# A change to a kernel

A Trainium2 kernel in raw Bass. Each change is traced through the code before it is run; then its result is given, and at the end why.

## The inputs

From the reference program:

~~~python
kernel_name = 'mk_flamingo_gated_d1_seqx_r8_75d11d'
~~~

The reference program's inputs, by name, type and shape:

~~~text
x: float32 [4, 512, 128]
ctx_1024: float32 [4, 77, 128]
mask_BxS2_bk0: bool [4, 77]
g_xattn: float32 [1]
g_ffn: float32 [1]
L0_xattn_W_Q: float32 [128, 128]
L0_xattn_b_Q: float32 [128]
L0_xattn_W_K: float32 [128, 128]
L0_xattn_b_K: float32 [128]
L0_xattn_W_V: float32 [128, 128]
L0_xattn_b_V: float32 [128]
L0_xattn_W_O: float32 [128, 128]
L0_xattn_b_O: float32 [128]
L0_ffn_Wr: float32 [128, 8]
L0_ffn_Wg: float32 [8, 128, 64]
L0_ffn_Wu: float32 [8, 128, 64]
L0_ffn_Wd: float32 [8, 64, 128]
L0_ffn_Sg: float32 [128, 128]
L0_ffn_Su: float32 [128, 128]
L0_ffn_Sd: float32 [128, 128]
L0_ffn_expert_bias: float32 [8]
~~~

## The kernel

This version passes the check below. Parts that the changes do not touch are left out, as marked.

~~~python
from contextlib import ExitStack
import concourse.bass as bass
from concourse import mybir
F32 = mybir.dt.float32
F32R = mybir.dt.float32r
U8 = mybir.dt.uint8
ALU = mybir.AluOpType
ACT = mybir.ActivationFunctionType
AX = mybir.AxisListType
P = 128
B = 4
S = 512
D = 128
NT = S // P
H = 16
DH = D // H
LK = 77
G = 4
HG = H // G
GR = HG * DH
TERMS = 3
KR = TERMS * GR
MR = 2 * HG
GK = HG * LK
HALF = 2 * GK
NC = 5
CH = 2 * NC
GS = 436
E = 8
FE = 64
EC = E * FE // P
FC = EC + 1
EPS = 1e-5
QB = 3
PR = 4
HR = 4
LAG = 2
CHUNKS = CH * B
FFN = FC * B
MAXIMA = G * NT
MAX_RUNS = [(MAXIMA // 2, 0, [3, 3, 2]), (0, 3, [3, 3, 3, 3, 2, 2]), (0, 10, [3, 3, 2, 2, 2, 2, 2]), (0, 20, [3, 3, 2, 2, 2, 2, 2])]
def chunk_rows(c):
    return min(P, HALF - P * c)
def kx_parts(half, c):
    parts = []
    if P * c < GK:
        parts.append((2 * half, 2 * half * GS + P * c))
    if P * c + chunk_rows(c) > GK:
        parts.append((2 * half + 1, 2 * half * GS + P + P * c))
    return parts
STEP = {
    "ln1_stats": [None, None, 0, 7], "ln1_apply": [None, None, 1, 9],
    "t1": [None, None, 2, 12], "xnt": [None, None, 2, 12], "q": [None, None, 3, 13],
    "qh": [None, None, 3, 13], "ql": [None, None, 4, 14],
    "k": [None, None, 4, 14], "kx": [None, 1, 5, 15], "v": [None, 3, 6, 16], "vr": [0, 4, 7, 17],
    "split_max": [2, 8, 16, 26], "mt": [3, 8, 17, 27],
    "inverse0": [7, 17, 27, 37], "normalise0": [8, 18, 28, 38], "inverse1": [12, 22, 32, None], "normalise1": [13, 23, 33, 42],
    "project": [14, 24, 34, 44], "residual": [15, 25, 35, 45], "ln2": [17, 27, 37, 46], "t2": [18, 28, 38, 47],
    "x2h": [18, 28, 38, 47], "x2l": [19, 29, 39, 47], "logits": [20, 30, 40, 48], "sum": [21, 31, 41, 48], "pick": [21, 31, 44, 49],
    "weights": [24, 34, 47, 52], "rt": [26, 36, 49, 54],
    "indicator": [8, 18],
    "wo": [1], "bo": [3], "bias": [4],
}
KX_BESIDE = [None, 4, 1, 1]
def due(stage, step):
    return [b for b, at in enumerate(STEP[stage]) if at == step]
def max_due(step):
    pairs = []
    for b, (before, start, run) in enumerate(MAX_RUNS):
        if start <= step < start + len(run):
            done = before + sum(run[:step - start])
            pairs += [(b, n) for n in range(done, done + run[step - start])]
    return pairs
def repeats_due(step):
    return [(b, i) for b in range(B) for i in range(3) if STEP["vr"][b] is not None and STEP["vr"][b] + i == step]
def drain_order():
    order = [("k", 0)] + [("mx", 0, n) for n in range(MAXIMA // 2)] + [("first_mt",), ("k", 1), ("v", 0)]
    for step in range(CHUNKS + FFN):
        if step >= CHUNKS:
            order.append(("up", step - CHUNKS))
        order += [("mx", b, n) for b, n in max_due(step)]
        for stage in ("mt", "k", "v"):
            order += [(stage, b) for b in due(stage, step)]
        order += [("vr", b, i) for b, i in repeats_due(step)]
        order += [("rt", b) for b in due("rt", step)]
    return order
DRAIN = {use: n for n, use in enumerate(drain_order())}
CHUNK_ORDER = [FC - 1] + list(range(EC))
def build(nc, x, ctx, mask, mask_t, g_att, g_ffn, w_q, b_q, b_qx, w_k, b_k, w_v, b_v, w_o, b_o,
          w_r, w_g, w_u, w_d, s_g, s_u, s_d, e_bias, out):
    with ExitStack() as stack:
        def sb(name, shape, dt=F32):
            return stack.enter_context(nc.sbuf_tensor(name, shape, dt))
        def ps(name):
            return stack.enter_context(nc.psum_tensor(name, [P, 512], F32))
        def sem(name):
            return stack.enter_context(nc.semaphore(name))
        X = sb("X", [P, B, NT, D])
        XR = sb("XR", [P, B, NT, D])
        CTX = sb("CTX", [LK, B, D])
        MASK8 = sb("MASK8", [LK, B, LK], U8); MASKT = sb("MASKT", [LK, B], U8)
        WQ = sb("WQ", [D, D]); WK = sb("WK", [D, D]); WV = sb("WV", [D, D]); WO = sb("WO", [D, D])
        BQ = sb("BQ", [D, 1]); BV = sb("BV", [D, 1]); BO = sb("BO", [P, D])
        BK = sb("BK", [KR, G]); BQX = sb("BQX", [KR, G])
        GATES = sb("GATES", [P, 2]); TG = sb("TG", [P, 2])
        WR = sb("WR", [D, E]); EB = sb("EB", [P, E])
        WGU = sb("WGU", [D, 2, FC * P])
        WD = sb("WD", [P, FC, D])
        ID = sb("ID", [P, P])
        NEG_HALF = sb("NEG_HALF", [P, NT]); EULER = sb("EULER", [P, NT])
        RANK = sb("RANK", [P, E])
        WKX = sb("WKX", [D, G, TERMS, GR])
        WOG = sb("WOG", [D, D])
        BVB = sb("BVB", [D, P])
        BIAS = sb("BIAS", [P, D])
        SEL = sb("SEL", [LK, 3, LK], F32R)
        BD = sb("BD", [P, NC, H // 2, DH])
        MK = sb("MK", [KR, HG])
        MI = sb("MI", [P, HG])
        MIH = sb("MIH", [H, H // 2])
        SELE0 = sb("SELE0", [2 * E, E])
        SELE = sb("SELE", [2 * E, E, FE], F32R)
        WGUH = sb("WGUH", [D, 2, FC * P], F32R); WGUL = sb("WGUL", [D, 2, FC * P], F32R)
        WRX = sb("WRX", [D, 2, E], F32R)
        WDG = sb("WDG", [P, FC, D])
        INV = sb("INV", [LK, B, LK]); RV = sb("RV", [LK, B])
        NV = sb("NV", [LK, B]); NV1 = sb("NV1", [LK, B]); RNV = sb("RNV", [LK, B])
        VC = sb("VC", [LK, B]); ALLM = sb("ALLM", [LK, B]); VE = sb("VE", [LK, B])
        AI = sb("AI", [LK, B, 2, LK])
        CT = sb("CT", [D, B, 2, LK])
        ST1 = sb("ST1", [P, B, NT, 6]); MV1 = sb("MV1", [P, B, NT, 2])
        VE1 = sb("VE1", [P, B, NT]); RS1 = sb("RS1", [P, B, NT])
        XN = sb("XN", [P, 2, NT, D]); XNT = sb("XNT", [D, 2, S])
        QH = sb("QH", [D, 2, S], F32R); QL = sb("QL", [D, 2, S], F32R)
        QX = sb("QX", [KR + MR, QB, G, S], F32R)
        KF = sb("KF", [KR, 2, G, LK]); KS = sb("KS", [KR, 2, G, LK], F32R)
        KX = sb("KX", [KR + MR, QB, G * GS], F32R)
        VF = sb("VF", [LK, 2, 2, D // 2])
        VRH = sb("VRH", [LK, 2, 4, D // 2], F32R); VRL = sb("VRL", [LK, 2, 2, D // 2], F32R)
        VBD = sb("VBD", [P, QB, NC, 2, P])
        MX = sb("MX", [P, B, NT, H])
        MHL = sb("MHL", [P, B, NT, G, 2, HG], F32R)
        MT = sb("MT", [2 * H, 2, S], F32R)
        PROB = sb("PROB", [P, PR, S])
        LD = sb("LD", [P, S]); RD = sb("RD", [P, S])
        AT = sb("AT", [D, S])
# ... lines 147 to 150 left out
        WQX = PROB[:, 0, 0:TERMS * D].rearrange("p (g j r) -> p g j r", g=G, j=TERMS)
        LG = sb("LG", [P, B, NT, E]); LG2 = sb("LG2", [P, B, NT, E])
        EQ = sb("EQ", [P, B, 2, NT, E]); CA = sb("CA", [P, B, 2, NT, E]); OH = sb("OH", [P, B, 2, NT, E])
        M12 = sb("M12", [P, B, 2, NT]); RK = sb("RK", [P, B, 2, NT])
        DM = sb("DM", [P, B, NT]); EX = sb("EX", [P, B, NT]); SM = sb("SM", [P, B, NT])
        W1 = sb("W1", [P, B, NT]); W2 = sb("W2", [P, B, NT])
        RA = sb("RA", [P, B, NT, E]); RB = sb("RB", [P, B, NT, E]); RW = sb("RW", [P, B, NT, E])
        RHL = sb("RHL", [P, B, NT, 2, E], F32R)
        RWT = sb("RWT", [2 * E, B, S], F32R)
        MT0, IND = RWT[:, B - 2:B], X2L[0:H].rearrange("p b s -> p (b s)")[:, S:S + HALF]
        AR = sb("AR", [P, 2, S])
        SL, HID, OUT = XNT, PROB, XN
# ... lines 163 to 172 left out
        d_q = [sem(f"d_q{b}") for b in range(B)]
# ... lines 174 to 180 left out
        prep = sem("prep")
        var1_ready = sem("var1_ready"); xn_ready = sem("xn_ready"); ql_ready = sem("ql_ready")
        ct_ready = sem("ct_ready"); ks_ready = sem("ks_ready"); vr_ready = sem("vr_ready")
        vbd_ready = sem("vbd_ready"); mhl_ready = sem("mhl_ready");
# ... lines 185 to 189 left out
        ar_ready = sem("ar_ready"); out_ready = sem("out_ready")
        wqx_ready = sem("wqx_ready"); q0h_ready = sem("q0h_ready"); q0l_ready = sem("q0l_ready")
        ct_done = sem("ct_done"); q0_done = sem("q0_done")
        tanh_ready = sem("tanh_ready"); ind_ready = sem("ind_ready")
        xnt_ready = sem("xnt_ready"); qh_ready = sem("qh_ready"); kx_ready = sem("kx_ready")
        exp_ready = sem("exp_ready"); ln_ready = sem("ln_ready"); rd_ready = sem("rd_ready")
        x2h_ready = sem("x2h_ready"); silu_ready = sem("silu_ready")
# ... lines 197 to 200 left out
        gate_done = sem("gate_done"); rw_done = sem("rw_done"); y_chunk = sem("y_chunk"); y_done = sem("y_done")
        PREP_MK, PREP_MI, PREP_MIH, PREP_SELE0, PREP_SEL, PREP_SELE, PREP_AI, PREP_AI2, PREP_WO, PREP_BVB = range(1, 11)
        CONST_ID, CONST_PAD, CONST_BD, CONST_RANK = 1, 2, 4, 5
        Q0_BANK = [sring[0], sring[1], acc[0], acc[1]]
        block = stack.enter_context(nc.Block())
        def tok(ap, b):
            return ap.rearrange("b (p t) d -> b p t d", t=NT)[b]
        def col(ap):
            return ap.rearrange("(p o) -> p o", o=1)
        def on_all(ap, n):
            return ap.rearrange("(o k) -> o k", o=1).to_broadcast([n, ap.shape[0]])
        @block.sync
        def _(sp):
            sp.dma_start(X[:, 0], tok(x, 0)).then_inc(d_x[0], 16)
            sp.dma_start(MASK8[:], mask.rearrange("(o b) k -> o b k", o=1).to_broadcast([LK, B, LK])).then_inc(d_mask, 16)
            sp.dma_start(MASKT[:], mask_t).then_inc(d_mask, 16)
            sp.dma_start(CTX[:], ctx.rearrange("b k d -> k b d")).then_inc(d_ctx, 16)
            sp.dma_start(X[:, 1], tok(x, 1)).then_inc(d_x[1], 16)
            sp.dma_start(WV[:], w_v).then_inc(d_wv, 16)
            sp.dma_start(BQ[:], col(b_q)).then_inc(d_bq1, 16)
            sp.dma_start(X[:, 2], tok(x, 2)).then_inc(d_x[2], 16)
            sp.dma_start(X[:, 3], tok(x, 3)).then_inc(d_x[3], 16)
            def send_q(b):
                if b >= QB:
                    sp.wait_ge(s_done, CH * (b - QB + 1))
                sp.wait_ge(qh_ready, b)
                sp.wait_ge(ql_ready, b)
                for g in range(G):
                    rows = slice(GR * g, GR * g + GR)
                    for term, src in enumerate((QH, QH, QL)):
                        sp.dma_start(QX[GR * term:GR * term + GR, b % QB, g, :].bitcast(F32),
                                     src[rows, b % 2, :].bitcast(F32)).then_inc(d_q[b], 16)
            def send_max(b):
                if b >= QB:
                    sp.wait_ge(s_done, CH * (b - QB + 1))
                sp.wait_ge(drained, DRAIN[("mt", b)] + 1)
                for g in range(G):
                    sp.dma_start(QX[KR:KR + MR, b % QB, g, :].bitcast(F32),
                                 MT[MR * g:MR * g + MR, b % 2, :].bitcast(F32)).then_inc(d_m[b], 16)
            sp.dma_start(WGU[:, 0, 0:EC * P].rearrange("d (e f) -> d e f", e=E), w_g.rearrange("e d f -> d e f")).then_inc(d_ffn, 16)
            sp.dma_start(WGU[:, 1, 0:EC * P].rearrange("d (e f) -> d e f", e=E), w_u.rearrange("e d f -> d e f")).then_inc(d_ffn, 16)
            sp.dma_start(WGU[:, 0, EC * P:], s_g).then_inc(d_ffn, 16)
            sp.dma_start(WGU[:, 1, EC * P:], s_u).then_inc(d_ffn, 16)
            sp.dma_start(WD[:, 0:EC, :], w_d.rearrange("(c e) f d -> (e f) c d", c=EC)).then_inc(d_ffn, 16)
            sp.dma_start(WD[:, EC, :], s_d).then_inc(d_ffn, 16)
            sp.dma_start(WR[:], w_r).then_inc(d_ffn, 16)
            send_q(1)
            for now in range(CHUNKS):
                for b in due("q", now):
                    send_q(b)
                for b in due("mt", now):
                    if b > 0:
                        send_max(b)
            for b in range(B):
                sp.wait_ge(out_ready, b + 1)
                sp.dma_start(tok(out, b), OUT[:, b % 2]).then_inc(d_out[b], 16)
            for b in range(B):
                sp.wait_ge(d_out[b], 16)
        @block.gpsimd
        def _(pool):
            steps = [0]
            def step(ins):
                steps[0] += 1
                ins.then_inc(pool_step, 1)
                pool.wait_ge(pool_step, steps[0])
# ... lines 266 to 269 left out
            step(pool.memset(EULER[:], 2.718281828459045))
            for term in range(TERMS):
                pool.dma_start(BK[GR * term:GR * term + GR, :], b_k).then_inc(d_bk, 16)
            def rstd(mv, ve, rs, b, ready):
                step(pool.tensor_scalar(ve[:, b], mv[:, b, :, 1], EPS, None, ALU.add))
                pool.tensor_tensor(rs[:, b], ve[:, b], NEG_HALF[:], ALU.pow).then_inc(ready, 1)
# ... lines 276 to 297 left out
            def residual_bias(b):
                pool.wait_ge(d_x[b], 16)
                pool.wait_ge(bias_ready, 1)
                pool.tensor_tensor(XR[:, b], X[:, b], BIAS[:].unsqueeze(1).to_broadcast([P, NT, D]), ALU.add).then_inc(xb_ready, 1)
# ... lines 302 to 325 left out
        def _(act):
# ... lines 327 to 329 left out
            for term in range(TERMS):
                act.dma_start(BQX[GR * term:GR * term + GR, :], b_qx).then_inc(d_bq, 16)
            def repeated(wx, w):
                return act.activation(wx, w[:].rearrange("p (g r) -> p g r", g=G).unsqueeze(2).to_broadcast([D, G, TERMS, GR]), ACT.Copy)
# ... lines 334 to 336 left out
            repeated(WKX[:], WK).then_inc(wqx_ready, 1)
            def xnt(b):
                act.wait_ge(t1_done, b + 1)
                if b == 2:
                    act.wait_ge(q0_done, G)
                if b == 3:
                    act.wait_ge(q_done, 1)
                act.activation(XNT[:, b % 2], pre[:], ACT.Copy).then_inc(xnt_ready, 1)
            def qh(b):
                act.wait_ge(q_done, b)
                if b >= 3:
                    act.wait_ge(d_q[b - 2], 16 * TERMS * G)
                act.activation(QH[:, b % 2], pre[:], ACT.Identity, bias=BQ[:]).then_inc(qh_ready, 1)
            def first_context(pair):
                act.wait_ge(ct_done, pair + 1)
                act.activation(CT[:, 2 * pair:2 * pair + 2].rearrange("p b a k -> p (b a k)"), post[:, 0:4 * LK], ACT.Copy).then_inc(ct_ready, 1)
            def first_queries(g):
                act.wait_ge(q0_done, g + 1)
                act.activation(QX[0:KR, 0, g], Q0_BANK[g][0:KR, :], ACT.Identity, bias=BQX[:, g:g + 1]).then_inc(q0h_ready, 1)
            def indicator(s):
                act.activation(KX[KR:KR + MR, s].rearrange("p (g c) -> p g c", g=G)[:, :, 0:GK]
                               .rearrange("p g (h k) -> p g h k", h=HG),
                               MI[KR:KR + MR, :].unsqueeze(1).unsqueeze(3).to_broadcast([MR, G, HG, LK]),
                               ACT.Copy).then_inc(ind_ready, 1)
            def kx(b, heads=range(HG)):
                act.wait_ge(ks_ready, b + 1)
                if b >= QB:
                    act.wait_ge(s_done, CH * (b - QB + 1))
                for h in heads:
                    act.activation(KX[0:KR, b % QB].rearrange("p (g c) -> p g c", g=G)[:, :, LK * h:LK * h + LK],
                                   KS[:, b % 2].bitcast(F32), ACT.Copy, scale=MK[:, h:h + 1]).then_inc(kx_ready, 1)
            def exp(n):
                rows = chunk_rows(n % NC)
                act.wait_ge(s_done, n + 1)
                if n >= PR:
                    act.wait_ge(pv_done, n - PR + 1)
                act.activation(PROB[0:rows, n % PR], sring[n % 2][0:rows, :], ACT.Exp, scale=DH ** -0.5).then_inc(exp_ready, 1)
            def inverse(b, half):
                n = 2 * b + half
                num, den = (slice(0, 64), slice(64, P)) if half == 0 else (slice(64, P), slice(0, 64))
                act.wait_ge(pv_done, NC * (n + 1))
                act.activation(LD[num], acc[n % 2][den, :], ACT.Ln).then_inc(ln_ready, 1)
                act.wait_ge(ln_ready, n + 1)
                if n >= 2:
                    act.wait_ge(at_ready, n - 1)
                act.activation(RD[num], LD[num], ACT.Exp, scale=-1.0).then_inc(rd_ready, 1)
            def x2h(b):
                act.wait_ge(t2_done, b + 1)
                act.activation(X2H[:, b], post[:], ACT.Copy).then_inc(x2h_ready, 1)
            xnt(0)
            act.wait_ge(d_bq, 48)
            first_queries(0)
            first_context(0)
            first_queries(1)
            kx(0)
            first_queries(2)
            first_queries(3)
            xnt(1)
            act.wait_ge(d_bq1, 16)
            qh(1)
            act.wait_ge(prep, PREP_MIH)
            act.activation(IND.rearrange("p (h k) -> p h k", k=LK), MIH[:].unsqueeze(2).to_broadcast([H, H // 2, LK]), ACT.Copy).then_inc(ind_ready, 1)
            indicator(1)
            first_context(1)
            act.wait_ge(d_gate, 32)
            act.activation(TG[:], GATES[:], ACT.Tanh).then_inc(tanh_ready, 1)
            nc.scalar.preload_act_table_set("natural_log_exp_and_others")
            def silu(n):
                act.wait_ge(gate_done, n + 1)
                if n >= 2:
                    act.wait_ge(drained, DRAIN[("up", n - 2)] + 1)
                act.activation(SL[:, n % 2], sring[n % 2][:], ACT.Silu).then_inc(silu_ready, 1)
            for now in range(CHUNKS + FFN):
                if now < CHUNKS:
                    exp(now)
                else:
                    silu(now - CHUNKS)
                for half in range(2):
                    for b in due(f"inverse{half}", now):
                        inverse(b, half)
                for b in due("xnt", now):
                    xnt(b)
                for b in due("qh", now):
                    qh(b)
                for b in range(1, B):
                    if 0 <= now - STEP["kx"][b] < HG // KX_BESIDE[b]:
                        first = KX_BESIDE[b] * (now - STEP["kx"][b])
                        kx(b, range(first, first + KX_BESIDE[b]))
# ... lines 425 to 429 left out
        def _(v):
            steps = [0]
            def step(ins):
                steps[0] += 1
                ins.then_inc(dve, 1)
                v.wait_ge(dve, steps[0])
            def mark(ins):
                steps[0] += 1
                ins.then_inc(dve, 1)
                return steps[0]
            def stats(src, st, mv, b, ready):
                for t in range(NT):
                    m = mark(v.bn_stats(st[:, b, t], src[:, b, t]))
                v.wait_ge(dve, m)
                for t in range(NT):
                    last = v.bn_aggr(mv[:, b, t], st[:, b, t])
                    if t < NT - 1:
                        mark(last)
                last.then_inc(ready, 1)
            def ln1_stats(b):
                v.wait_ge(d_x[b], 16)
                stats(X, ST1, MV1, b, var1_ready)
            def ln1_apply(b):
                v.wait_ge(rs1_ready, b + 1)
                if b >= 2:
                    v.wait_ge(t1_done, b - 1)
                for t in range(NT):
                    v.tensor_scalar(XN[:, b % 2, t], X[:, b, t], MV1[:, b, t, 0:1], RS1[:, b, t:t + 1],
                                    ALU.subtract, ALU.mult).then_inc(xn_ready, 1)
            def ql(b):
                v.wait_ge(q_done, b)
                v.wait_ge(qh_ready, b)
                if b >= 3:
                    v.wait_ge(d_q[b - 2], 16 * TERMS * G)
                v.scalar_tensor_tensor(QL[:, b % 2], pre[:], BQ[:], QH[:, b % 2].bitcast(F32), ALU.add, ALU.subtract).then_inc(ql_ready, 1)
            def first_queries(g):
                lo = slice(2 * GR, KR)
                v.wait_ge(q0h_ready, g + 1)
                v.scalar_tensor_tensor(QX[lo, 0, g], Q0_BANK[g][lo, :], BQX[lo, g:g + 1], QX[lo, 0, g].bitcast(F32),
                                       ALU.add, ALU.subtract).then_inc(q0l_ready, 1)
            def full(use):
                v.wait_ge(filled, DRAIN[use] + 1)
                return dring[DRAIN[use] % 2]
            def keys_k(b):
                bank = full(("k", b))
                v.tensor_tensor(KF[:, b % 2], bank[0:KR, 0:GK].rearrange("p (g k) -> p g k", g=G),
                                BK[:].unsqueeze(2).to_broadcast([KR, G, LK]), ALU.add).then_inc(drained, 1)
                v.wait_ge(drained, DRAIN[("k", b)] + 1)
                if b >= 2:
                    v.wait_ge(kx_ready, HG * (b - 1))
                step(v.tensor_copy(KS[:, b % 2], KF[:, b % 2]))
                lo = slice(GR, 2 * GR)
                v.tensor_tensor(KS[lo, b % 2], KF[lo, b % 2], KS[lo, b % 2].bitcast(F32), ALU.subtract).then_inc(ks_ready, 1)
            def keys_v(b):
                bank = full(("v", b))
                v.tensor_scalar(VF[:, b % 2], bank[0:LK, 0:D].rearrange("p (a c) -> p a c", a=2), VE[:, b:b + 1], None, ALU.mult).then_inc(drained, 1)
                v.wait_ge(drained, DRAIN[("v", b)] + 1)
                if b >= 2:
                    v.wait_ge(filled, DRAIN[("vr", b - 2, 2)] + 1)
                mark(v.tensor_copy(VRH[:, b % 2, 0:4:3], VF[:, b % 2]))
                step(v.tensor_copy(VRH[:, b % 2, 1:3], VE[:, b:b + 1].unsqueeze(2).to_broadcast([LK, 2, D // 2])))
                v.tensor_tensor(VRL[:, b % 2], VF[:, b % 2], VRH[:, b % 2, 0:4:3].bitcast(F32), ALU.subtract).then_inc(vr_ready, 1)
            def keys_vr(b, i):
# ... lines 493 to 496 left out
                v.tensor_tensor(VBD[:, b % QB, first:last].rearrange("p c a (t n) -> p c (a t) n", t=2),
                                bank[:, 0:(last - first) * 2 * P].rearrange("p (c q n) -> p c q n", q=4, n=P // 2),
                                BD[:, first:last].rearrange("p c h d -> p c (h d)").unsqueeze(2).to_broadcast([P, last - first, 4, P // 2]),
                                ALU.mult).then_inc(drained, 1)
            def maximum(b, n):
                bank = full(("mx", b, n))
                g, t = n // NT, n % NT
                v.tensor_reduce(MX[:, b, t, HG * g:HG * g + HG], bank[:, 0:GK].rearrange("p (h k) -> p h k", k=LK), AX.X, ALU.max).then_inc(drained, 1)
            def split_max(b):
                v.wait_ge(drained, DRAIN[("mx", b, MAXIMA - 1)] + 1)
                mx = MX[:, b].rearrange("p t (g r) -> p (t g) r", g=G)
                hl = MHL[:, b].rearrange("p t g m r -> p (t g) m r")
                step(v.tensor_scalar(hl[:, :, 0, :], mx, -1.0, None, ALU.mult))
                v.scalar_tensor_tensor(hl[:, :, 1, :], mx, -1.0, hl[:, :, 0, :].bitcast(F32), ALU.mult, ALU.subtract).then_inc(mhl_ready, 1)
            def split_first_max(half):
                v.wait_ge(drained, DRAIN[("mx", 0, MAXIMA // 2 * (half + 1) - 1)] + 1)
                groups = range(G // 2 * half, G // 2 * (half + 1))
                for g in groups:
                    m = mark(v.tensor_scalar(MHL[:, 0, :, g, 0], MX[:, 0, :, HG * g:HG * g + HG], -1.0, None, ALU.mult))
                v.wait_ge(dve, m)
                for g in groups:
                    v.scalar_tensor_tensor(MHL[:, 0, :, g, 1], MX[:, 0, :, HG * g:HG * g + HG], -1.0, MHL[:, 0, :, g, 0].bitcast(F32),
                                           ALU.mult, ALU.subtract).then_inc(mhl_ready, 1)
            def first_max_rows(half):
                bank = full(("mt", 0) if half else ("first_mt",))
                v.tensor_copy(MT0[:, half], bank[0:H, :]).then_inc(drained, 1)
            def max_rows(b):
                bank = full(("mt", b))
                if b == 3:
                    v.wait_ge(d_m[1], 16 * G)
                v.tensor_copy(MT[:, b % 2], bank[0:2 * H, :]).then_inc(drained, 1)
            def normalise(b, half):
                n = 2 * b + half
                num, den = (slice(0, 64), slice(64, P)) if half == 0 else (slice(64, P), slice(0, 64))
                if n < 2 * B - 1:
                    v.wait_ge(rd_ready, n + 1)
                else:
                    v.wait_ge(pv_done, NC * (n + 1))
                    v.wait_ge(at_ready, n - 1)
                    step(v.reciprocal(RD[num], acc[n % 2][den, :]))
                if b >= 1:
                    v.wait_ge(o_done, b)
                v.tensor_tensor(AT[num], acc[n % 2][num, :], RD[num], ALU.mult).then_inc(at_ready, 1)
            def residual(b):
                v.wait_ge(o_done, b + 1)
                v.wait_ge(xb_ready, b + 1)
                v.tensor_tensor(XR[:, b].rearrange("p t d -> p (t d)"), post[:], XR[:, b].rearrange("p t d -> p (t d)"), ALU.add).then_inc(x1_ready, 1)
                v.wait_ge(x1_ready, b + 1)
                stats(XR, ST2, MV2, b, var2_ready)
            def ln2_apply(b):
                v.wait_ge(rs2_ready, b + 1)
                if b >= 1:
                    v.wait_ge(t2_done, b)
                for t in range(NT):
                    v.tensor_scalar(XN2[:, t], XR[:, b, t], MV2[:, b, t, 0:1], RS2[:, b, t:t + 1],
                                    ALU.subtract, ALU.mult).then_inc(xn2_ready, 1)
            def x2l(b):
                v.wait_ge(x2h_ready, b + 1)
                v.tensor_tensor(X2L[:, b], post[:], X2H[:, b].bitcast(F32), ALU.subtract).then_inc(x2l_ready, 1)
            def over_experts(a):
                return a.unsqueeze(2).to_broadcast([P, NT, E])
            def over_tiles(a):
                return a.unsqueeze(1).to_broadcast([P, NT, E])
            def pick(b, k, logits):
                step(v.tensor_reduce(M12[:, b, k], logits, AX.X, ALU.max))
                step(v.tensor_tensor(EQ[:, b, k], logits, over_experts(M12[:, b, k]), ALU.is_equal))
                step(v.tensor_tensor(CA[:, b, k], EQ[:, b, k], over_tiles(RANK[:]), ALU.mult))
                step(v.tensor_reduce(RK[:, b, k], CA[:, b, k], AX.X, ALU.max))
                step(v.tensor_tensor(OH[:, b, k], over_tiles(RANK[:]), over_experts(RK[:, b, k]), ALU.is_equal))
            def logit_sum(b):
                v.wait_ge(lg_done, b + 1)
                v.tensor_reduce(LG2[:, b], post[:, 0:NT * 2 * E].rearrange("p (t m e) -> p t e m", t=NT, m=2), AX.X, ALU.add).then_inc(lg_ready, 1)
            def route_pick(b):
                v.wait_ge(lg_ready, b + 1)
                v.wait_ge(const_ready, CONST_RANK)
                step(v.tensor_tensor(LG[:, b], LG2[:, b], over_tiles(EB[:]), ALU.add))
                pick(b, 0, LG[:, b])
                step(v.scalar_tensor_tensor(LG2[:, b], OH[:, b, 0], -3.0e38, LG[:, b], ALU.mult, ALU.add))
                pick(b, 1, LG2[:, b])
                v.tensor_tensor(DM[:, b], M12[:, b, 1], M12[:, b, 0], ALU.subtract).then_inc(dm_ready, 1)
            def route_weights(b):
                v.wait_ge(ex_ready, b + 1)
                step(v.tensor_scalar(SM[:, b], EX[:, b], 1.0, None, ALU.add))
                step(v.reciprocal(W1[:, b], SM[:, b]))
                step(v.tensor_tensor(W2[:, b], EX[:, b], W1[:, b], ALU.mult))
                mark(v.tensor_tensor(RA[:, b], OH[:, b, 0], over_experts(W1[:, b]), ALU.mult))
                step(v.tensor_tensor(RB[:, b], OH[:, b, 1], over_experts(W2[:, b]), ALU.mult))
                step(v.tensor_tensor(RW[:, b], RA[:, b], RB[:, b], ALU.add))
                step(v.tensor_copy(RHL[:, b, :, 0], RW[:, b]))
                v.tensor_tensor(RHL[:, b, :, 1], RW[:, b], RHL[:, b, :, 0].bitcast(F32), ALU.subtract).then_inc(rhl_ready, 1)
            def finish_rows(b):
                v.wait_ge(y_done, b + 1)
                if b >= 2:
                    v.wait_ge(d_out[b - 2], 16)
                bank = y_bank[b % 2]
                v.tensor_tensor(OUT[:, b % 2].rearrange("p t d -> p (t d)"), bank[:], XR[:, b].rearrange("p t d -> p (t d)"), ALU.add).then_inc(out_ready, 1)
            v.wait_ge(const_ready, CONST_ID)
            v.tensor_reduce(MK[:], ID[0:KR, 0:KR].rearrange("p (j h d) -> p h j d", j=TERMS, h=HG), AX.XY, ALU.add).then_inc(prep, 1)
            v.tensor_reduce(MI[KR:KR + MR], ID[KR:KR + MR, KR:KR + MR].rearrange("p (j h) -> p h j", h=HG), AX.X, ALU.add).then_inc(prep, 1)
            v.tensor_reduce(MIH[:].rearrange("p (g h) -> p g h", h=HG), ID[0:H, 0:H].rearrange("p (g j h) -> p g h j", h=HG, j=2), AX.X, ALU.add).then_inc(prep, 1)
            v.tensor_reduce(SELE0[:], ID[0:2 * E, 0:2 * E].rearrange("p (j e) -> p e j", j=2), AX.X, ALU.add).then_inc(prep, 1)
            v.tensor_copy(SEL[:], ID[0:LK, 0:LK].unsqueeze(1).to_broadcast([LK, 3, LK])).then_inc(prep, 1)
            v.wait_ge(prep, PREP_SELE0)
            v.tensor_copy(SELE[:], SELE0[:].unsqueeze(2).to_broadcast([2 * E, E, FE])).then_inc(prep, 1)
            ln1_stats(0)
            v.wait_ge(d_mask, 32)
# ... lines 603 to 613 left out
            def mixing(b0, b1):
                for b in range(b0, b1):
                    mark_a = mark(v.scalar_tensor_tensor(AI[:, b, 0], ID[0:LK, 0:LK], VC[:, b:b + 1], ID[0:LK, 0:LK], ALU.mult, ALU.mult))
                v.wait_ge(dve, mark_a)
                for b in range(b0, b1):
                    last = v.scalar_tensor_tensor(AI[:, b, 0], INV[:, b], RV[:, b:b + 1], AI[:, b, 0], ALU.mult, ALU.add)
                    if b < b1 - 1:
                        mark(last)
                last.then_inc(prep, 1)
            mixing(0, 2)
            ln1_stats(1)
            mixing(2, B)
            mark(v.tensor_tensor(VE[:], VC[:], ALLM[:], ALU.add))
            first_queries(0)
            ln1_apply(1)
            v.wait_ge(d_bk, 48)
            keys_k(0)
            first_queries(1)
            for n in range(MAXIMA // 2):
                maximum(0, n)
            split_first_max(0)
            first_queries(2)
            first_max_rows(0)
            first_queries(3)
            keys_k(1)
            keys_v(0)
            ql(1)
            v.wait_ge(const_ready, CONST_BD)
            def hidden(n):
                c, b = CHUNK_ORDER[n % FC], n // FC
                bank = full(("up", n))
                if n < HR:
                    v.wait_ge(pv_done, CHUNKS - HR + n + 1)
                elif (n - HR) % FC < FC - 1:
                    v.wait_ge(y_chunk, (n - HR) - (n - HR) // FC + 1)
                else:
                    v.wait_ge(y_done, (n - HR) // FC + 1)
                v.wait_ge(silu_ready, n + 1)
                if c == FC - 1:
                    v.tensor_tensor(HID[:, n % HR], SL[:, n % 2], bank[:], ALU.mult).then_inc(drained, 1)
                else:
                    v.wait_ge(rw_done, EC * b + c + 1)
                    v.tensor_tensor(AR[:, n % 2], SL[:, n % 2], rw_bank[:], ALU.mult).then_inc(ar_ready, 1)
                    v.wait_ge(ar_ready, EC * b + c + 1)
                    v.tensor_tensor(HID[:, n % HR], AR[:, n % 2], bank[:], ALU.mult).then_inc(drained, 1)
            for now in range(CHUNKS + FFN):
                if now >= CHUNKS:
                    hidden(now - CHUNKS)
                for half in range(2):
                    for b in due(f"normalise{half}", now):
                        normalise(b, half)
                for b, n in max_due(now):
                    maximum(b, n)
                for b in due("split_max", now):
                    if b == 0:
                        split_first_max(1)
                    else:
                        split_max(b)
                for b in due("ql", now):
                    ql(b)
                for _ in due("wo", now):
                    v.wait_ge(tanh_ready, 1)
                    v.wait_ge(d_att, 64)
                    v.tensor_scalar(WOG[:], WO[:], TG[:, 0:1], None, ALU.mult).then_inc(prep, 1)
                    v.tensor_copy(BVB[:], BV[:].to_broadcast([D, P])).then_inc(prep, 1)
                for _ in due("bias", now):
                    v.wait_ge(bo_done, 1)
                    v.scalar_tensor_tensor(BIAS[:], BO[:], TG[:, 0:1], post[:, 0:D], ALU.mult, ALU.add).then_inc(bias_ready, 1)
                for b in due("mt", now):
                    if b == 0:
                        first_max_rows(1)
                    else:
                        max_rows(b)
                for b in due("k", now):
# ... lines 688 to 698 left out
                for b in due("ln1_stats", now):
                    ln1_stats(b)
                for b in due("ln1_apply", now):
                    ln1_apply(b)
                for b in due("sum", now):
                    logit_sum(b)
                for b in due("pick", now):
                    route_pick(b)
                for b in due("weights", now):
                    route_weights(b)
                for b in due("rt", now):
                    v.tensor_copy(RWT[:, b], full(("rt", b))[0:2 * E, :]).then_inc(drained, 1)
                if now > CHUNKS + FC and (now - CHUNKS) % FC == LAG:
                    finish_rows((now - CHUNKS) // FC - 1)
            finish_rows(B - 1)
        @block.tensor
        def _(pe):
            def drained_bank(use):
                n = DRAIN[use]
                if n >= 2:
                    pe.wait_ge(drained, n - 1)
                return dring[n % 2]
            def t1(b):
                pe.wait_ge(xn_ready, NT * (b + 1))
                if b == 1:
                    pe.wait_ge(xnt_ready, 1)
                if b >= 2:
                    pe.wait_ge(qh_ready, b - 1)
                    pe.wait_ge(ql_ready, b - 1)
                for t in range(NT):
                    last = pe.transpose(pre[:, P * t:P * t + P], XN[:, b % 2, t], ID[:])
                last.then_inc(t1_done, 1)
            def q(b):
                pe.wait_ge(xnt_ready, b + 1)
                pe.matmul(pre[:], WQ[:], XNT[:, b % 2], start=True, stop=True).then_inc(q_done, 1)
            def context(pair):
                if pair > 0:
                    pe.wait_ge(ct_ready, pair)
                for b in (2 * pair, 2 * pair + 1):
                    at = 2 * LK * (b - 2 * pair)
                    last = pe.matmul(post[:, at:at + 2 * LK], CTX[:, b], AI[:, b].rearrange("p a k -> p (a k)"), start=True, stop=True)
                last.then_inc(ct_done, 1)
            def first_queries(g):
                pe.matmul(Q0_BANK[g][0:KR, :], WQX[:, g].rearrange("p j r -> p (j r)"), XNT[:, 0], start=True, stop=True).then_inc(q0_done, 1)
            def keys_k(b):
                bank = drained_bank(("k", b))
                pe.wait_ge(ct_ready, b // 2 + 1)
                for g in range(G):
                    last = pe.matmul(bank[0:KR, LK * g:LK * g + LK], WKX[:, g].rearrange("p a r -> p (a r)"), CT[:, b, 0],
                                     start=True, stop=True)
                last.then_inc(filled, 1)
            def keys_v(b):
                bank = drained_bank(("v", b))
                pe.matmul(bank[0:LK, 0:D], CT[:, b, 1], WV[:], start=True, stop=True).then_inc(filled, 1)
            def keys_vr(b, i):
                bank = drained_bank(("vr", b, i))
                pe.wait_ge(vr_ready, b + 1)
                sel = SEL[:].rearrange("p a k -> p (a k)")
                for c in range(2 * i, min(2 * i + 2, NC)):
                    at = P * c % LK
                    both = bank[:, 2 * P * (c - 2 * i):2 * P * (c - 2 * i + 1)]
                    pe.matmul(both, sel[:, at:at + P], VRH[:, b % 2].rearrange("p a n -> p (a n)"), start=True, stop=False)
                    last = pe.matmul(both.rearrange("p (q n) -> p q n", q=4)[:, 0:4:3], sel[:, at:at + P], VRL[:, b % 2],
                                     start=False, stop=True)
                last.then_inc(filled, 1)
            def maximum(b, n):
                bank = drained_bank(("mx", b, n))
                g, t = n // NT, n % NT
                pe.matmul(bank[:, 0:GK], QX[0:KR, b % QB, g, P * t:P * t + P], KX[0:KR, b % QB, GS * g:GS * g + GK],
                          start=True, stop=True).then_inc(filled, 1)
            def first_max_rows(half):
                bank = drained_bank(("mt", 0) if half else ("first_mt",))
                pe.wait_ge(mhl_ready, G // 2 * (half + 1))
                for t in range(NT):
                    rows = MHL[:, 0, t, G // 2 * half:G // 2 * (half + 1)].rearrange("p g m r -> p (g m r)")
                    last = pe.transpose(bank[0:H, P * t:P * t + P], rows.bitcast(F32), ID[:])
                last.then_inc(filled, 1)
            def max_rows(b):
                bank = drained_bank(("mt", b))
                pe.wait_ge(mhl_ready, G + b)
                for t in range(NT):
                    last = pe.transpose(bank[0:2 * H, P * t:P * t + P], MHL[:, b, t].rearrange("p g m r -> p (g m r)").bitcast(F32), ID[:])
                last.then_inc(filled, 1)
            def scores(n):
                b, i = n // CH, n % CH
                half, c = i // NC, i % NC
                rows = chunk_rows(c)
                if n >= 2:
                    pe.wait_ge(exp_ready, n - 1)
                parts = kx_parts(half, c)
                depth = KR if b == 0 else KR + MR
                for k, (g, at) in enumerate(parts):
                    last = pe.matmul(sring[n % 2][0:rows, :], KX[0:depth, b % QB, at:at + rows], QX[0:depth, b % QB, g],
                                     start=(k == 0), stop=(b > 0 and k == len(parts) - 1))
                if b == 0:
                    if c == 0:
                        pe.wait_ge(drained, DRAIN[("mt", 0) if half else ("first_mt",)] + 1)
                    last = pe.matmul(sring[n % 2][0:rows, :], IND[:, P * c:P * c + rows], MT0[:, half], start=False, stop=True)
                last.then_inc(s_done, 1)
            def weigh(n):
                b, i = n // CH, n % CH
                half, c = i // NC, i % NC
                rows = chunk_rows(c)
                if c == 0 and 2 * b + half >= 2:
                    pe.wait_ge(at_ready, 2 * b + half - 1)
                pe.wait_ge(exp_ready, n + 1)
                last = pe.matmul(acc[(2 * b + half) % 2][:], VBD[0:rows, b % QB, c, half], PROB[0:rows, n % PR],
                                 start=(c == 0), stop=(c == NC - 1))
                last.then_inc(pv_done, 1)
            def project(b):
                pe.wait_ge(at_ready, 2 * b + 2)
                pe.wait_ge(*((lg_ready, b) if b >= 1 else (bias_ready, 1)))
                for t in range(NT):
                    last = pe.matmul(post[:, D * t:D * t + D], AT[:, P * t:P * t + P], WOG[:], start=True, stop=True)
                last.then_inc(o_done, 1)
            def t2(b):
                pe.wait_ge(xn2_ready, NT * (b + 1))
                for t in range(NT):
                    last = pe.transpose(post[:, P * t:P * t + P], XN2[:, t], ID[:])
                last.then_inc(t2_done, 1)
# ... lines 819 to 828 left out
            def routing_rows(b):
                pe.wait_ge(rhl_ready, b + 1)
                bank = drained_bank(("rt", b))
                for t in range(NT):
                    last = pe.transpose(bank[0:2 * E, P * t:P * t + P], RHL[:, b, t].rearrange("p m e -> p (m e)").bitcast(F32), ID[:])
                last.then_inc(filled, 1)
            def split_product(bank, w, c, b, done):
                at = slice(P * c, P * c + P)
                for k, (wt, xt) in enumerate(((WGUH, X2H), (WGUH, X2L), (WGUL, X2H))):
                    last = pe.matmul(bank[:], wt[:, w, at], xt[:, b], start=(k == 0), stop=(k == 2))
                last.then_inc(done, 1)
            def gate_up(n):
                b, c = n // FC, CHUNK_ORDER[n % FC]
                if n < 2:
                    pe.wait_ge(exp_ready, CH * B - 1 + n)
                else:
                    pe.wait_ge(silu_ready, n - 1)
                split_product(sring[n % 2], 0, c, b, gate_done)
                split_product(drained_bank(("up", n)), 1, c, b, filled)
                if c < EC:
                    m = EC * b + c
                    if m >= 1:
                        pe.wait_ge(ar_ready, m)
                    else:
                        pe.wait_ge(at_ready, 2 * B - 1)
                    pe.wait_ge(drained, DRAIN[("rt", b)] + 1)
                    pe.matmul(rw_bank[:], SELE[:, 2 * c:2 * c + 2].rearrange("p e f -> p (e f)"), RWT[:, b], start=True, stop=True).then_inc(rw_done, 1)
            def down(n):
                b, k = n // FC, n % FC
                c = CHUNK_ORDER[k]
                bank = y_bank[b % 2]
                pe.wait_ge(drained, DRAIN[("up", n)] + 1)
                if k == 0 and b == 0:
                    pe.wait_ge(wffn_ready, 5)
                if k == 0 and b == 1:
                    pe.wait_ge(at_ready, 2 * B)
                if k == 0 and b >= 2:
                    pe.wait_ge(out_ready, b - 1)
                for t in range(NT):
                    last = pe.matmul(bank[:, D * t:D * t + D], HID[:, n % HR, P * t:P * t + P], WDG[:, c],
                                     start=(k == 0 and t == 0), stop=(k == FC - 1 and t == NT - 1), skip_group_check=True)
                last.then_inc(y_done if k == FC - 1 else y_chunk, 1)
            pe.wait_ge(const_ready, CONST_ID)
            t1(0)
            pe.wait_ge(wqx_ready, 1)
            pe.wait_ge(xnt_ready, 1)
            first_queries(0)
            pe.wait_ge(d_ctx, 16)
            pe.wait_ge(prep, PREP_AI)
            context(0)
            first_queries(1)
            pe.wait_ge(wqx_ready, 2)
            keys_k(0)
            first_queries(2)
            first_queries(3)
            t1(1)
            pe.wait_ge(kx_ready, HG)
            for n in range(MAXIMA // 2):
                if n % NT == 0:
                    pe.wait_ge(q0l_ready, n // NT + 1)
                maximum(0, n)
                if n == NT:
                    pe.wait_ge(prep, PREP_AI2)
                    context(1)
                    q(1)
            first_max_rows(0)
            keys_k(1)
            pe.wait_ge(d_wv, 16)
            keys_v(0)
            pe.wait_ge(const_ready, CONST_PAD)
            for now in range(CHUNKS + FFN + LAG):
                if now < CHUNKS:
                    if now % CH == 0:
                        pe.wait_ge(ind_ready, now // CH + 1)
                        if now > 0:
                            pe.wait_ge(d_m[now // CH], 16 * G)
                    scores(now)
                elif now < CHUNKS + FFN:
                    if now == CHUNKS:
                        pe.wait_ge(wffn_ready, 4)
                    gate_up(now - CHUNKS)
                for b, n in max_due(now):
                    if b == 0 and n % NT == 0:
                        pe.wait_ge(q0l_ready, n // NT + 1)
                    if b > 0 and n == 0:
                        pe.wait_ge(kx_ready, HG * (b + 1))
                        pe.wait_ge(d_q[b], 16 * TERMS * G)
                    maximum(b, n)
                for b in due("t1", now):
                    t1(b)
                for b in due("q", now):
                    q(b)
                for _ in due("bo", now):
                    pe.wait_ge(prep, PREP_BVB)
                    pe.wait_ge(ct_ready, 2)
                    pe.matmul(post[:, 0:D], BVB[:], WOG[:], start=True, stop=True).then_inc(bo_done, 1)
                for b in due("project", now):
                    project(b)
                for b in due("t2", now):
                    t2(b)
                for b in due("mt", now):
                    if b == 0:
                        first_max_rows(1)
                    else:
                        max_rows(b)
                for b in due("k", now):
                    keys_k(b)
                for b in due("v", now):
                    keys_v(b)
                for b in due("logits", now):
                    logits(b)
                for b, i in repeats_due(now):
                    keys_vr(b, i)
                for b in due("rt", now):
                    routing_rows(b)
                if LAG <= now < CHUNKS + LAG:
                    weigh(now - LAG)
                elif now >= CHUNKS + LAG:
                    down(now - CHUNKS - LAG)
def kernel(**inputs):
    import numpy as np
    import concourse.bacc as bacc
    from concourse.bass_utils import run_bass_kernel_spmd
    names = ["x", "ctx_1024", "mask_BxS2_bk0", "g_xattn", "g_ffn",
             "L0_xattn_W_Q", "L0_xattn_b_Q", "L0_xattn_W_K", "L0_xattn_b_K", "L0_xattn_W_V", "L0_xattn_b_V",
             "L0_xattn_W_O", "L0_xattn_b_O", "L0_ffn_Wr", "L0_ffn_Wg", "L0_ffn_Wu", "L0_ffn_Wd",
             "L0_ffn_Sg", "L0_ffn_Su", "L0_ffn_Sd", "L0_ffn_expert_bias"]
    nc = bacc.Bacc("TRN2", target_bir_lowering=False, num_devices=1)
    arrays, args = {}, []
    for name in names:
        a = np.ascontiguousarray(inputs[name])
        if name == "L0_xattn_b_K":
            a = np.ascontiguousarray(a.reshape(G, GR).T)
        views = [a]
        if name == "mask_BxS2_bk0":
            views.append(np.ascontiguousarray(a.T))
        if name == "L0_xattn_b_Q":
            views.append(np.ascontiguousarray(a.reshape(G, GR).T))
        for i, a in enumerate(views):
            arrays[f"in{i}_{name}"] = a
            args.append(nc.dram_tensor(f"in{i}_{name}", a.shape, mybir.dt.from_np(a.dtype), kind="ExternalInput").ap())
    result = nc.dram_tensor("out_0", (B, S, D), F32, kind="ExternalOutput").ap()
    build(nc, *args, result)
    return run_bass_kernel_spmd(nc, [arrays], core_ids=[0]).results[0]["out_0"]
~~~

## The check

Each version is built for the chip and then run in the instruction-level simulator with its race detector on. The run must end, and the outputs must be finite and agree with the reference within bounds. A version can fail by a data race, a semaphore race, a deadlock, NaN or inf, wrong values, a read of memory that it has not written, or a refusal by the build. The simulator fills memory that was never written with NaN and refuses most reads of bytes that still belong to an earlier tile.

## Change 1, to the kernel above

~~~diff
--- before.py
+++ after.py
@@ -70,7 +70,7 @@
         if start <= step < start + len(run):
             done = before + sum(run[:step - start])
             pairs += [(b, n) for n in range(done, done + run[step - start])]
-    return pairs
+    return pairs[:(len(pairs) + 1) // 2], pairs[(len(pairs) + 1) // 2:]
 def repeats_due(step):
     return [(b, i) for b in range(B) for i in range(3) if STEP["vr"][b] is not None and STEP["vr"][b] + i == step]
 def drain_order():
@@ -78,11 +78,13 @@
     for step in range(CHUNKS + FFN):
         if step >= CHUNKS:
             order.append(("up", step - CHUNKS))
-        order += [("mx", b, n) for b, n in max_due(step)]
+        early, late = max_due(step)
+        order += [("mx", b, n) for b, n in early]
         for stage in ("mt", "k", "v"):
             order += [(stage, b) for b in due(stage, step)]
         order += [("vr", b, i) for b, i in repeats_due(step)]
         order += [("rt", b) for b in due("rt", step)]
+        order += [("mx", b, n) for b, n in late]
     return order
 DRAIN = {use: n for n, use in enumerate(drain_order())}
 CHUNK_ORDER = [FC - 1] + list(range(EC))
@@ -224,10 +226,11 @@
                 if b >= QB:
                     sp.wait_ge(s_done, CH * (b - QB + 1))
                 sp.wait_ge(qh_ready, b)
-                sp.wait_ge(ql_ready, b)
-                for g in range(G):
-                    rows = slice(GR * g, GR * g + GR)
-                    for term, src in enumerate((QH, QH, QL)):
+                for term, src in enumerate((QH, QH, QL)):
+                    if src is QL:
+                        sp.wait_ge(ql_ready, b)
+                    for g in range(G):
+                        rows = slice(GR * g, GR * g + GR)
                         sp.dma_start(QX[GR * term:GR * term + GR, b % QB, g, :].bitcast(F32),
                                      src[rows, b % 2, :].bitcast(F32)).then_inc(d_q[b], 16)
             def send_max(b):
@@ -388,12 +391,12 @@
             first_queries(0)
             first_context(0)
             first_queries(1)
+            xnt(1)
             kx(0)
+            act.wait_ge(d_bq1, 16)
+            qh(1)
             first_queries(2)
             first_queries(3)
-            xnt(1)
-            act.wait_ge(d_bq1, 16)
-            qh(1)
             act.wait_ge(prep, PREP_MIH)
             act.activation(IND.rearrange("p (h k) -> p h k", k=LK), MIH[:].unsqueeze(2).to_broadcast([H, H // 2, LK]), ACT.Copy).then_inc(ind_ready, 1)
             indicator(1)
@@ -631,13 +634,14 @@
             first_queries(1)
             for n in range(MAXIMA // 2):
                 maximum(0, n)
+                if n == 1:
+                    ql(1)
             split_first_max(0)
             first_queries(2)
             first_max_rows(0)
             first_queries(3)
             keys_k(1)
             keys_v(0)
-            ql(1)
             v.wait_ge(const_ready, CONST_BD)
             def hidden(n):
                 c, b = CHUNK_ORDER[n % FC], n // FC
@@ -662,7 +666,8 @@
                 for half in range(2):
                     for b in due(f"normalise{half}", now):
                         normalise(b, half)
-                for b, n in max_due(now):
+                early, late = max_due(now)
+                for b, n in early:
                     maximum(b, n)
                 for b in due("split_max", now):
                     if b == 0:
@@ -708,6 +713,8 @@
                     route_weights(b)
                 for b in due("rt", now):
                     v.tensor_copy(RWT[:, b], full(("rt", b))[0:2 * E, :]).then_inc(drained, 1)
+                for b, n in late:
+                    maximum(b, n)
                 if now > CHUNKS + FC and (now - CHUNKS) % FC == LAG:
                     finish_rows((now - CHUNKS) // FC - 1)
             finish_rows(B - 1)
@@ -764,6 +771,11 @@
             def maximum(b, n):
                 bank = drained_bank(("mx", b, n))
                 g, t = n // NT, n % NT
+                if b == 0 and t == 0:
+                    pe.wait_ge(q0l_ready, g + 1)
+                if b > 0 and n == 0:
+                    pe.wait_ge(kx_ready, HG * (b + 1))
+                    pe.wait_ge(d_q[b], 16 * TERMS * G)
                 pe.matmul(bank[:, 0:GK], QX[0:KR, b % QB, g, P * t:P * t + P], KX[0:KR, b % QB, GS * g:GS * g + GK],
                           start=True, stop=True).then_inc(filled, 1)
             def first_max_rows(half):
@@ -879,18 +891,15 @@
             first_queries(1)
             pe.wait_ge(wqx_ready, 2)
             keys_k(0)
+            t1(1)
             first_queries(2)
+            q(1)
             first_queries(3)
-            t1(1)
             pe.wait_ge(kx_ready, HG)
             for n in range(MAXIMA // 2):
-                if n % NT == 0:
-                    pe.wait_ge(q0l_ready, n // NT + 1)
                 maximum(0, n)
-                if n == NT:
-                    pe.wait_ge(prep, PREP_AI2)
-                    context(1)
-                    q(1)
+            pe.wait_ge(prep, PREP_AI2)
+            context(1)
             first_max_rows(0)
             keys_k(1)
             pe.wait_ge(d_wv, 16)
@@ -907,12 +916,8 @@
                     if now == CHUNKS:
                         pe.wait_ge(wffn_ready, 4)
                     gate_up(now - CHUNKS)
-                for b, n in max_due(now):
-                    if b == 0 and n % NT == 0:
-                        pe.wait_ge(q0l_ready, n // NT + 1)
-                    if b > 0 and n == 0:
-                        pe.wait_ge(kx_ready, HG * (b + 1))
-                        pe.wait_ge(d_q[b], 16 * TERMS * G)
+                early, late = max_due(now) if now < CHUNKS else ([], [])
+                for b, n in early:
                     maximum(b, n)
                 for b in due("t1", now):
                     t1(b)
@@ -945,6 +950,8 @@
                     weigh(now - LAG)
                 elif now >= CHUNKS + LAG:
                     down(now - CHUNKS - LAG)
+                for b, n in late:
+                    maximum(b, n)
 def kernel(**inputs):
     import numpy as np
     import concourse.bacc as bacc
~~~

### Trace

1. The hunks, in diff order.
 - `max_due` returns a pair of lists, early and late halves.
 - `drain_order` puts late ("mx") entries after ("rt"), renumbering `DRAIN` and the `dring` banks.
 - `send_q` sends QH rows before waiting for `ql_ready` and sends QL last; `d_q[b]` is still incremented.
 - ACT prologue: `xnt(1)` goes before `kx(0)`, and `qh(1)` before `first_queries(2)`.
 - DVE prologue: `ql(1)` moves to just after `maximum(0, 1)`.
 - DVE loop: early maxima stay at the old place; late ones follow the "rt" copy.
 - PE `maximum` now holds the waits on `q0l_ready`, `kx_ready` and `d_q`.
 - PE prologue: `t1(1)` and `q(1)` are earlier, and `context(1)` comes after the eight maxima.
 - PE loop: early maxima at the old place, late ones after `weigh` or `down`.

2. Does every caller handle the pair? The drain order, the DVE loop and the PE loop all unpack it. PE uses `([], [])` from `CHUNKS` on. The last run starts at 20 and has 7 entries, so it ends at step 26, below `CHUNKS` = 40, and nothing is lost. Names are assigned before use on every trip.

3. Do the new drain numbers agree among the printed uses? MAXIMA = 16. The prologue gives k0 = 0, mx0..mx7 = 1..8, first_mt = 9, k1 = 10, v0 = 11. Step 0 has mx8, 9, 10: early 8 and 9 take 12 and 13, vr(0,0) takes 14, late mx10 takes 15. Step 1: mx11 = 16, mx12 = 17, vr(0,1) = 18, mx13 = 19. Step 2 has only (0,14) and (0,15), because batch 1 starts at 3: mx14 = 20, vr(0,2) = 21, mx15 = 22. PE issues late maxima after `routing_rows` and DVE after the rt copy, so both follow the list. The body of DVE `keys_vr` is partly left out; its printed end drains once with `.then_inc(drained, 1)`.

4. `send_q(1)`: can a QL row leave before it is written? The loop reaches `src is QL` only on its third term and waits `ql_ready >= 1` there. The first two terms read QH behind `qh_ready >= 1`. The count stays 3 * 4 DMAs, 192, matching `16 * TERMS * G`. Destination rows are disjoint by term and g. This closes.

5. Prologue order on PE and ACT: is there a cycle? PE does `keys_k(0)` after `ct_ready >= 1`, which ACT's `first_context(0)` supplies. Then `t1(1)` needs `xn_ready >= 8`; DVE's `ln1_apply(1)` follows `first_queries(0)`, whose `q0h_ready >= 1` comes from ACT's first activation. ACT `xnt(1)` waits `t1_done >= 2`, and PE `q(1)` waits `xnt_ready >= 2`. The bank `pre` is thus read by ACT before `q(1)` overwrites it. ACT `kx(0)` needs `ks_ready >= 1`, from DVE `keys_k(0)`, which needs the filled k0 bank and `d_bk`. ACT `qh(1)` needs `q_done >= 1`, which PE posts after `first_queries(2)`, a matmul with no wait in its body. No cycle appears.

6. Does DVE `ql(1)` block in the maxima? It follows `maximum(0, 1)`. PE filled mx0 after `kx_ready >= 4` and `q0l_ready >= 1`. `qh_ready >= 1` comes from ACT after `kx(0)`, with nothing from DVE beyond `keys_k(0)`. The read of `pre` by DVE is ordered after ACT's read by that wait. The next writer of `pre`, `t1(2)`, waits `qh_ready >= 1` and `ql_ready >= 1`. Closed.

7. `maximum` waits on PE: g = 1 at n = 4 needs `q0l_ready >= 2`, posted by DVE before its maxima. g = 2 at n = 8 and g = 3 at n = 12 need 3 and 4, posted before the DVE loop. `context(1)` waits `prep` and `ct_ready >= 1`; its result reaches `keys_k(1)` through ACT's `first_context(1)`. Closed.

8. Who reads MX after a late maximum? `STEP["split_max"]` is [2, 8, 16, 26]. Runs end at 2 for b = 0 (0 + 3 entries), 8 for b = 1 (3 + 6), 16 for b = 2 (10 + 7) and 26 for b = 3 (20 + 7). So every split falls in the same step as the last maxima of its batch. Each final run entry is 2, which gives early one and late one: n = 15 is always late unless another batch shares the step, and none does.

9. Trace DVE at `now` = 2. Early: `maximum(0, 14)`, drain 20, posts `drained` = 21. Then `due("split_max", 2)` gives b = 0 and calls `split_first_max(1)`. Its first line is `v.wait_ge(drained, DRAIN[("mx", 0, MAXIMA // 2 * (half + 1) - 1)] + 1)`, with index 8 * 2 - 1 = 15, so it needs `drained >= 23`. Increment 22 belongs to vr(0,2) and increment 23 to `maximum(0, 15)`. Both are issued later on this same DVE stream, the second in `for b, n in late:` near the end of the trip.

10. Could something else raise `drained`? Every printed increment of it is on DVE, in drain-list order, and PE only waits on it. The mx15 increment itself is attached to a `tensor_reduce` behind the blocked wait. The engine's stream is in order, so the wait cannot be passed.

11. What do the others do then? PE vr(0,2), use 21, needs `drained >= 20`, and mx15, use 22, needs 21: both are met, so PE fills them. At step 3 `first_max_rows(1)` waits `mhl_ready >= 4`, which only `split_first_max(1)` can complete; `split_first_max(0)` gave 2. PE stops there, ACT soon lacks `s_done`, and SP's `send_q` and `send_max` follow.

12. Is an earlier fault visible? Steps 4 to 7 show no unordered access in the moved prologue, and no operand shape was altered. The old placement ran both maxima before the split, so the hang comes from the split of the list.

13. Forecast: a hang certain on every schedule. DVE waits at step 2 for `drained` 23, which its own later `maximum(0, 15)` would supply. Batches 1 to 3 repeat the fault but are never reached.

Verdict before the run: it deadlocks (chance of passing: 2 in 100).

### Result

The version deadlocked.

~~~text
DeadlockException: Deadlock detected!
simulate(): machine quiescent with 20 timeline(s) still parked — deadlock:
  core 0 I-1463: parked on SemWait { wait: SyncWait { sync_type: semaphore, id: 145, ant_name: Some("drained"), wait_mode: sem_ge_imm, wait_value: Some(22), wait_reg: None }, receive_overhead_ns: 12 }
  core 0 I-201: parked on SemWait { wait: SyncWait { sync_type: semaphore, id: 136, ant_name: Some("var1_ready"), wait_mode: sem_ge_imm, wait_value: Some(4), wait_reg: None }, receive_overhead_ns: 35 }
  core 0 I-300: parked on SemWait { wait: SyncWait { sync_type: semaphore, id: 173, ant_name: Some("q_done"), wait_mode: sem_ge_imm, wait_value: Some(2), wait_reg: None }, receive_overhead_ns: 8 }
  core 0 I-698: parked on SemWait { wait: SyncWait { sync_type: semaphore, id: 145, ant_name: Some("drained"), wait_mode: sem_ge_imm, wait_value: Some(23), wait_reg: None }, receive_overhead_ns: 7 }
[cut]
~~~

## Trying a fix

Step 9 found this: I-698 is DVE parked on `drained` 23, owed by its own late `maximum(0, 15)`. PE's wait for 22 is `maximum(1, 0)`, use 23. A repair must put each batch's final maxima ahead of its split, batches 1 to 3 included; the message is cut.

~~~diff
--- before.py
+++ after.py
@@ -71,5 +71,6 @@
             done = before + sum(run[:step - start])
             pairs += [(b, n) for n in range(done, done + run[step - start])]
-    return pairs[:(len(pairs) + 1) // 2], pairs[(len(pairs) + 1) // 2:]
+    cut = len(pairs) if any(n == MAXIMA - 1 for _, n in pairs) else (len(pairs) + 1) // 2
+    return pairs[:cut], pairs[cut:]
 def repeats_due(step):
     return [(b, i) for b in range(B) for i in range(3) if STEP["vr"][b] is not None and STEP["vr"][b] + i == step]
~~~

Only steps 2, 8, 16 and 26 lose their late maximum, so every split, and `max_rows(1)` in step 8, follows the maxima it needs. The list, DVE and PE share `max_due` and stay in step. `vr(0, 2)` becomes use 22; PE's `mx(1, 1)`, use 24, waits for its drain before `weigh(4)`. The moved prologue could still hide an unordered access, as could left-out lines, but its printed waits close. Chance of passing: 89 in 100.

The patched version passed the check.

The run confirms that keeping each batch's final two maxima early ends the circular wait; it found no second fault behind it. It does not prove each moved hunk alone, and the patched version was not run on a chip. The patch cures the fault rather than quieting the check. It gives up the late half in steps 2, 8, 16 and 26; the other steps of the runs keep theirs.

## Why change 1 failed

The deciding rule comes from the code: a wait cannot be met by an increment issued behind it on the same in-order engine. The Trainium skill's page on debugging hangs lists unsatisfiable semaphore waits as a cause, so a chip would hang too (not run).

Before the change DVE ran all of a step's maxima ahead of `split_max`, so a split in the same step as its batch's last maxima was safe.

The trace in hindsight. The forecast was right. Steps 8 and 9 decided it, and the count that the message gives for I-698 agrees with their arithmetic.

Step 11 is false in "`first_max_rows(1)` ... PE stops there": PE stops earlier, at `maximum(1, 0)`, which needs `drained` 22 while the count is 21. Also false there is "ACT soon lacks `s_done`": `scores(3)` was issued, so ACT gets through `exp(3)` and parks in `qh(2)` on `q_done` 2, as I-300 shows.

Step 5 is false in "ACT's first activation": `repeated` and `xnt(0)` come before `first_queries(0)`. Step 6 is false in "nothing from DVE beyond `keys_k(0)`": `qh(1)` also depends on `ln1_apply(1)` through `xn_ready` 8. DVE issues that before its maxima, so the step's closure stands, and the patched version ran through it.

Step 7 is false in "its result reaches `keys_k(1)`". `keys_k(1)` reads `CT[:, 1, 0]` and waits for `ct_ready` 1, which `context(0)` and `first_context(0)` supply. `context(1)` makes the rows of batches 2 and 3, which `keys_k(2)` and `keys_k(3)` read behind `ct_ready` 2. The forecast does not rest on this.

Step 3 rested partly on the left-out body of `keys_vr`. No second fault was named, and the run of the patched version showed none.

To carry over. When part of a loop trip's work moves to the end of the trip, check every consumer earlier in that trip on the same engine: compare the count it waits for with the increments already issued, above all on the last trip of each run.
